# A change to a kernel

A Trainium2 kernel in Tile for eight cores. Each change is traced through the code before it is run; then its result is given, and at the end why.

## The inputs

From the reference program:

~~~python
kernel_name = 'mk_adaln_d2_jaxref_r8_8f2392'
~~~

The reference program's inputs, by name, type and shape, before any split over the cores:

~~~text
L0_attn_hidden_states: bfloat16 [1, 2048, 128]
L0_attn_Wq: bfloat16 [128, 128]
L0_attn_bq: bfloat16 [128]
L0_attn_Wk: bfloat16 [128, 128]
L0_attn_bk: bfloat16 [128]
L0_attn_Wv: bfloat16 [128, 128]
L0_attn_bv: bfloat16 [128]
L0_attn_Wo: bfloat16 [128, 128]
L0_attn_bo: bfloat16 [128]
L0_ffn_Wg: bfloat16 [128, 8]
L0_ffn_bg: bfloat16 [8]
L0_ffn_W1: bfloat16 [8, 128, 512]
L0_ffn_b1: bfloat16 [8, 512]
L0_ffn_W2: bfloat16 [8, 512, 128]
L0_ffn_b2: bfloat16 [8, 128]
L0_c: bfloat16 [1, 128]
L0_wmod: bfloat16 [128, 768]
L1_attn_slope_rate: bfloat16 [8, 1, 1]
L1_attn_qkvu_w: bfloat16 [512, 128]
L1_attn_qkvu_b: bfloat16 [512]
L1_attn_out_w: bfloat16 [128, 128]
L1_attn_out_b: bfloat16 [128]
L1_attn_theta: bfloat16 [8, 1, 16]
L1_ffn_router_W: bfloat16 [128, 15]
L1_ffn_router_b: bfloat16 [15]
L1_ffn_sW1: bfloat16 [128, 128]
L1_ffn_sb1: bfloat16 [128]
L1_ffn_sW2: bfloat16 [128, 128]
L1_ffn_sb2: bfloat16 [128]
L1_ffn_eW1: bfloat16 [15, 128, 128]
L1_ffn_eb1: bfloat16 [15, 128]
L1_ffn_eW2: bfloat16 [15, 128, 128]
L1_ffn_eb2: bfloat16 [15, 128]
L1_c: bfloat16 [1, 128]
L1_wmod: bfloat16 [128, 768]
~~~

## The kernel

This version passes the check below. Parts that the changes do not touch are left out, as marked.

~~~python
import numpy as np
import concourse.bass as bass
from concourse import mybir
f32 = mybir.dt.float32
bf = mybir.dt.bfloat16
A = mybir.AluOpType
AF = mybir.ActivationFunctionType
X = mybir.AxisListType.X
G8 = [list(range(8))]
T = 2048
def input_shard_spec():
    return {}
def _coef():
    i = np.arange(128)[:, None]
    a = np.arange(16)[None, :]
    co = np.zeros((8, 2, 128, 16))
    for r in range(1, 8):
        th = 2 * np.pi * ((r * (128 * a + i)) % T) / T
        co[r, 0] = np.cos(th)
        co[r, 1] = -np.sin(th)
    co[0, 0] = (a % 2 == 0) * np.ones((128, 1))
    co[0, 1] = (a % 2 == 1) * np.ones((128, 1))
    return co
def _tables():
# ... lines 25 to 70 left out
    for s in range(8):
# ... lines 72 to 77 left out
        ts[s, :, 34] = -msp
        ts[s, :, 35] = 1.0 if s == 0 else 0.0
        ts[s, :, 36] = 256.0 * s
        for R in range(8):
            ts[s, :, 40 + R] = 1.0 if R < s else 0.0
            ts[s, :, 48 + R] = 1.0 if R > s else 0.0
    full = np.concatenate([ts, t1.reshape(8, 128, 512), tb.reshape(8, 128, 512), tu.reshape(8, 128, 516),
                           ti.reshape(8, 128, 512), tf.reshape(8, 128, 512)], axis=2)
    return np.ascontiguousarray(full.astype(np.float32))
def _consts():
# ... lines 88 to 90 left out
    nrow = np.tile(np.arange(256.0)[None, :], (128, 1))
# ... lines 92 to 102 left out
def kernel(tc, ins, outs):
    nc = tc.nc
    out = outs[0]
    I = ins
    tab_d = nc.inline_tensor(_tables(), name="tab_d")
    con_d = nc.inline_tensor(_consts(), name="con_d")
    V, S, P, PE = nc.vector, nc.scalar, nc.gpsimd, nc.tensor
    SYNC = mybir.DependencyInfo(mybir.DependencyClass.Sync, mybir.DependencyReason.DATA)
    def after(a, b):
        tc.add_manual_dep(a.ins, b.ins.name, SYNC, reason="order")
    with tc.sbuf_pool(name="sb", bufs=1) as sb, tc.psum_pool(name="pp", bufs=1) as pp, tc.manual_schedule():
        def t(shape, dt=f32, name=None):
            return sb.tile(shape, dt, name=name)
        def ps(dt=f32, tag="ps"):
            return pp.tile([128, 512 if dt == f32 else 1024], dt, tag=tag, name=tag, bufs={"ps": 5, "pr": 2, "dm": 1}[tag])
        def pr(dt=f32):
            return ps(dt, "pr")
        oneb = t([128, 512], bf, "oneb")
        V.memset(oneb[:], 1.0)
# ... lines 122 to 132 left out
        def padded(n):
            zo[0] += n
            return zp[:, (zo[0] - n) // 2:zo[0] // 2].bitcast(bf)
# ... lines 136 to 148 left out
        def warm(n, cols=512):
            for _ in range(n):
                PE.matmul(dm[:, 0:cols], lhsT=oneb[:, 0:128], rhs=oneb[:, 0:cols], start=True, stop=True)
        def load(name, ap, shape, eng=nc.sync, dt=bf):
            w = t(shape, dt, "w_" + name)
            eng.dma_start(out=w[:], in_=ap)
            return w
        def col(n):
            return I[n].rearrange("(c o) -> c o", o=1)
        def row(n):
            return I[n].rearrange("(o c) -> o c", o=1)
# ... lines 160 to 165 left out
        nc.scalar.dma_start(out=xs[:, 1, :], in_=xv[bass.ds(pida, 1), 1].rearrange("o S j c -> (o S) j c"))
        c0 = load("c0", I["L0_c"].rearrange("o c -> c o"), [128, 1], nc.gpsimd)
        con = t([128, 133 + 192 + 128 + 256 + 512], f32, "con")
        nc.gpsimd.dma_start(out=con[:, 0:133], in_=con_d[:, 0:133])
        Wq = load("wq", I["L0_attn_Wq"][:, :], [128, 128], nc.gpsimd)
        Wk = load("wk", I["L0_attn_Wk"][:, :], [128, 128], nc.gpsimd)
        wm0 = load("wm0", I["L0_wmod"][:, :], [128, 768], nc.gpsimd)
        Wv = load("wv", I["L0_attn_Wv"][:, :], [128, 128], nc.gpsimd)
        c1 = load("c1", I["L1_c"].rearrange("o c -> c o"), [128, 1], nc.gpsimd)
        NT = 64 + 512 + 512 + 516 + 512 + 512
        tab = t([128, NT], f32, "tab")
# ... lines 177 to 201 left out
        def loads_spectrum(ev_):
            ds = [nc.sync.dma_start(out=con[:, 133:709], in_=con_d[:, 133:709]),
                  nc.sync.dma_start(out=tab[:, 1604:2116], in_=tabp[:, 1604:2116]),
                  nc.sync.dma_start(out=tab[:, 2116:2628], in_=tabp[:, 2116:2628])]
            after(ds[0], ev_)
# ... lines 207 to 247 left out
        def bnt(nm):
            return t([128, 2, 6], f32, nm + "st"), t([128, 2, 2], f32, nm + "mv")
        def bnst(xin, sm_, b):
            V.bn_stats(sm_[0][:, b, :], xin[:, b, :])
        def bnag(sm_):
            for b in range(2):
                V.bn_aggr(sm_[1][:, b, :], sm_[0][:, b, :])
            return sm_[1]
        def stats(xin, nm):
            sm_ = bnt(nm)
            for b in range(2):
                bnst(xin, sm_, b)
            return bnag(sm_)
        def rstd(rr, src, eps):
            S.activation(rr[:], src, AF.Ln, bias=eps[:])
            return S.activation(rr[:], rr[:], AF.Exp, scale=-0.5)
        def zcol(zout, xin, mv, rr, b):
            V.tensor_scalar(zout[:, b, :], in0=xin[:, b, :], scalar1=mv[:, b, 0:1],
                            scalar2=rr[:, b:b + 1], op0=A.subtract, op1=A.mult)
        def exchange(dst, src, pat, kind="rearrange"):
            with tc.collective(replica_groups=G8, shared_outs=[dst], sems=1) as cc:
                (r,) = cc.sems
                inc = cc.remote_dma_broadcast_einops(dst, src, remote_sem=r, **{kind: pat})
                cc.wait_inc(r, inc, acquire=[dst])
        def hilo(dst, src):
            V.tensor_copy(dst[:, :, 0], src)
            V.tensor_tensor(dst[:, :, 1], in0=src, in1=dst[:, :, 0], op=A.subtract)
        def mod_cols_pe(hl, wm):
            pm = pr()
            for j in range(6):
                PE.matmul(pm[:, 2 * j:2 * j + 2], lhsT=wm[:, 128 * j:128 * j + 128], rhs=hl[:, 0, :], start=True, stop=True)
            return pm
        def mod_cols(pm, nm):
            mc = t([128, 6], f32, nm + "mc")
            V.tensor_reduce(mc[:], pm[:, 0:12].rearrange("p (j k) -> p j k", k=2), axis=X, op=A.add)
            mcv = mc[:].rearrange("p (a b) -> p a b", b=3)[:, :, 1]
            V.tensor_scalar(mcv, in0=mcv, scalar1=1.0, scalar2=None, op0=A.add)
            return mc
        def gate_rows_pe(hl, wm, nm):
            prw = pr()
            for n_, j in enumerate((2, 5)):
                for k in range(2):
                    PE.matmul(prw[:, 128 * n_:128 * n_ + 128], lhsT=hl[:, 0, k:k + 1].to_broadcast([128, 128]),
                              rhs=wm[:, 128 * j:128 * j + 128], start=(k == 0), stop=(k == 1))
            g = t([128, 256], f32, nm + "g")
            S.copy(g[:], prw[:, 0:256])
            return g
        def gate_rows(g, nm, lo=0, hi=256):
            sg = t([128, 256], f32, nm + "sg")[:, lo:hi]
            ng = t([128, 256], f32, nm + "ng")[:, lo:hi]
            g = g[:, lo:hi]
            V.tensor_scalar(sg, in0=g, scalar1=0.0, scalar2=2.0, op0=A.is_ge, op1=A.mult)
            V.tensor_scalar(ng, in0=g, scalar1=-1.0, scalar2=0.25, op0=A.mult, op1=A.max)
            V.tensor_tensor(g, in0=g, in1=ng, op=A.max)
            V.scalar_tensor_tensor(g, in0=sg, scalar=-1.0, in1=g, op0=A.add, op1=A.mult)
# ... lines 303 to 322 left out
        py = [ps(), ps()]
# ... lines 324 to 331 left out
        mc0 = mod_cols(mod_cols_pe(hl0, wm0), "m0")
        pt = pr(bf)
        for n_, w in enumerate((Wq, Wk)):
            PE.transpose(pt[:, 128 * n_:128 * n_ + 128], w[:], identb[:])
# ... lines 336 to 342 left out
        for n_, w in enumerate((Wq, Wk, Wv)):
            PE.matmul(pb[:, 2 * n_:2 * n_ + 2], lhsT=w[:], rhs=sah[:, 0, :], start=True, stop=True)
        gr0 = gate_rows_pe(hl0, wm0, "m0")
        GT = t([128, 128], f32, "GT")
# ... lines 347 to 349 left out
        for n_, bb_ in enumerate((bq, bk, bv)):
# ... lines 351 to 358 left out
        for d in range(2):
            P.tensor_copy(thd[:, :, :, d, :].rearrange("p g h d -> p (g h) d"), theta[:].rearrange("p (a d) -> p a d", d=16))
        P.tensor_copy(sld[:].rearrange("p g h d -> p (g h) d"), slope[:].unsqueeze(2).to_broadcast([1, 8, 32]))
        px = [ps(), ps()]
        for q in range(2):
# ... lines 364 to 369 left out
        pp_ = [ps(), ps()]
        ptv = pr(bf)
        PE.transpose(ptv[:, 0:128], Wv[:], identb[:])
        S.copy(wT[:, 2], ptv[:, 0:128])
        pu = pr()
        for q in range(2):
            PE.matmul(pp_[q][:, 0:128], lhsT=GT[:], rhs=Xs[:, 128 * q:128 * q + 128], start=True, stop=True)
            if q == 0:
# ... lines 378 to 381 left out
                gr0a = gr0[:, 0:128]
                V.tensor_scalar(g0sg[:], in0=gr0a, scalar1=0.0, scalar2=2.0, op0=A.is_ge, op1=A.mult)
                V.tensor_scalar(g0ng[:], in0=gr0a, scalar1=-1.0, scalar2=0.25, op0=A.mult, op1=A.max)
                V.tensor_copy(Xs[:, 128:256], px[1][:, 0:128])
        TP = t([128, 2, 256], f32, "TP")
        def cross(q):
            V.scalar_tensor_tensor(TP[:, q].rearrange("p (a b) -> p a b", a=2), in0=pp_[q][:, 0:128].unsqueeze(1).to_broadcast([128, 2, 128]),
                                   scalar=mc0[:, 1:2], in1=Xs[:, 128 * q:128 * q + 256].rearrange("p (a b) -> p a b", a=2), op0=A.mult, op1=A.mult)
        cross(0)
# ... lines 391 to 393 left out
        E_ = t([128, 1], f32, "E_")
        V.scalar_tensor_tensor(E_[:], in0=Xs[:, 128:129], scalar=um[:, 0:1], in1=um[:, 1:2], op0=A.mult, op1=A.add)
        pS = ps()
        def csum(o, n, w, src, first=False, last=False):
            PE.matmul(pS[:, o:o + n], lhsT=w[:], rhs=src, start=first, stop=last, skip_group_check=True)
# ... lines 399 to 402 left out
        csum(257, 1, onef, E_[:], last=True)
        pg2 = pr()
        PE.matmul(pg2[:, 128:256], lhsT=wT[:, 2, :], rhs=Wo[:], start=True, stop=True)
        for k in range(2):
# ... lines 407 to 411 left out
        V.tensor_tensor(gr0a, in0=gr0a, in1=g0ng[:], op=A.max)
        V.scalar_tensor_tensor(gr0a, in0=g0sg[:], scalar=-1.0, in1=gr0a, op0=A.add, op1=A.mult)
        U = t([128, 2], f32, "U")
# ... lines 415 to 426 left out
        g0n = t([128, 128], f32, "g0n")
        P.tensor_scalar(g0s[:], in0=gr0b, scalar1=0.0, scalar2=None, op0=A.is_ge)
        P.tensor_scalar(g0n[:], in0=gr0b, scalar1=-0.25, scalar2=None, op0=A.min)
        P.tensor_scalar(gr0b, in0=gr0b, scalar1=0.25, scalar2=None, op0=A.max)
# ... lines 431 to 458 left out
        S.copy(thes[:, 8:16], pth[:, 8:16])
        pY = pr()
        PE.matmul(pY[:, 0:128], lhsT=Xs[:, 0:128], rhs=Wvo[:], start=True, stop=True)
        PE.matmul(pY[:, 128:256], lhsT=Xs[:, 128:256], rhs=Wvo[:], start=True, stop=False)
# ... lines 463 to 470 left out
        V.tensor_tensor(borow[:], in0=bo[:], in1=gr0[0:1, 0:128], op=A.mult)
        pbo = pr()
        PE.matmul(pbo[:, 0:128], lhsT=onef[0:1, :], rhs=borow[:], start=True, stop=True)
        warm(4)
# ... lines 475 to 478 left out
        MAG = 12582912.0
# ... lines 480 to 487 left out
        def gate_w(W, mc, n, nm):
            wgm = t([128, n], f32, nm + "wgm")
            V.tensor_scalar(wgm[:], in0=W[:], scalar1=mc[:, 4:5], scalar2=None, op0=A.mult)
            return wgm
        def gate_bias(psc, sbh, W, brow, n):
            for b in range(2):
                o = psc[:, 16 * b:16 * b + n]
                PE.matmul(o, lhsT=oneb[:, 0:128], rhs=brow[:], start=(b == 0), stop=False, skip_group_check=True)
                for k in range(2):
                    PE.matmul(o, lhsT=sbh[:, 0, k:k + 1].to_broadcast([128, 128]), rhs=W[:], start=False, stop=False, skip_group_check=True)
        def top24(dst, src, w):
            V.max(dst[:, 0:8], src)
            V.match_replace(w[:, 0, :], in_to_replace=dst[:, 0:8], in_values=src, imm_value=-3e38)
            V.max(dst[:, 8:16], w[:, 0, :])
            V.match_replace(w[:, 1, :], in_to_replace=dst[:, 8:16], in_values=w[:, 0, :], imm_value=-3e38)
            V.max(dst[:, 16:24], w[:, 1, :])
        v24 = t([8, 24], f32, "v24")
        top24(v24, pT[0:8, 0:256], t([8, 2, 256], f32, "w16"))
        vx = t([8, 8, 24], f32, "vx")
        V.tensor_tensor(vx[:], in0=v24[:].unsqueeze(1).to_broadcast([8, 8, 24]),
                        in1=ddiag[0:8, :].rearrange("p (a b) -> p a b", a=8), op=A.mult)
        V.scalar_tensor_tensor(yB[:, 128:256], in0=pY[:, 0:128], scalar=tsm[:, 32:33], in1=yB[:, 128:256], op0=A.mult, op1=A.subtract)
        pF = ps()
        PE.matmul(pF[:, 0:192], lhsT=onef[0:8, :], rhs=vx[:].rearrange("p a b -> p (a b)"), start=True, stop=True)
        xsb = t([128, 2, 128], f32, "xsb")
        V.tensor_tensor(xsb[:], in0=pbo[:, 0:128].unsqueeze(1).to_broadcast([128, 2, 128]), in1=xs[:], op=A.add)
        pm1 = mod_cols_pe(hl1, wm1)
        gr1 = gate_rows_pe(hl1, wm1, "m1")
# ... lines 516 to 518 left out
        wsel = t([128, 16], f32, "wsel")
        V.scalar_tensor_tensor(wsel[:], in0=acs[:], scalar=g24[:, 21:22], in1=acs[:], op0=A.is_ge, op1=A.mult)
        yw = t([128, 2], f32, "yw")
        jk = t([128, 2, 16], f32, "jk")
# ... lines 523 to 553 left out
        wkvu = t([128, 384], bf, "wkvu")
        pq = pr(bf)
        for g in range(4):
            PE.transpose(pq[:, 128 * g:128 * g + 128], qw[:, g, :], identb[:])
        psc = pr()
        gate_bias(psc, sbh0, Wg, bg, 8)
        warm(3)
# ... lines 561 to 563 left out
        wg2 = [P.tensor_tensor(W2[:, k, 2 * e2:2 * e2 + 2, :], in0=W2[:, k, 2 * e2:2 * e2 + 2, :],
                               in1=gr0[:, 128:256].unsqueeze(1).to_broadcast([128, 2, 128]), op=A.mult)
               for k in range(2) for e2 in range(4)]
        P.tensor_tensor(b2[0:8], in0=b2[0:8], in1=gr0[0:8, 128:256], op=A.mult)
# ... lines 568 to 576 left out
        for k in range(2, 4):
            for e2 in range(4):
                P.tensor_tensor(W2[:, k, 2 * e2:2 * e2 + 2, :], in0=W2[:, k, 2 * e2:2 * e2 + 2, :],
                                in1=gr0[:, 128:256].unsqueeze(1).to_broadcast([128, 2, 128]), op=A.mult)
        S.activation(thes[:, 2:4], thes[:, 2:4], AF.Exp)
        S.activation(thes[:, 8:16], thes[:, 8:16], AF.Exp)
# ... lines 583 to 585 left out
        def norm_T(xin, sm_, mc, js, jc, nm, fill, want_z=True, mid=None):
# ... lines 587 to 589 left out
            if not want_z:
                S.preload_act_table_set("silu_and_others")
            z = t([128, 2, 128], f32 if want_z else bf, nm + "z")
            hT = t([128, 256], bf, nm + "hT")
            zT = t([128, 256], f32, nm + "zT") if want_z else None
            pz = [ps(), ps()] if want_z else [ps(bf), ps(bf)]
            if mid:
                mid()
# ... lines 598 to 616 left out
        def fill2():
            for b in range(2):
                warm(1)
                PE.matmul(pac[:, 128 * b:128 * b + 128], lhsT=ident, rhs=x1[:, b, :], start=(b == 0), stop=False, skip_group_check=True)
            warm(3)
# ... lines 622 to 626 left out
        V.tensor_reduce(m8[:], scv, axis=X, op=A.max)
        V.tensor_tensor(oh[:, :, 0:8], in0=scv, in1=m8[:].unsqueeze(2).to_broadcast([128, 2, 8]), op=A.is_ge)
        pmk = [ps(bf), pr(bf), pr(bf)]
        for e in range(8):
            q_, o_ = (0, 0) if e < 2 else (1, 512) if e < 4 else (2, 1024)
            for b in range(2):
                PE.transpose(pmk[q_][:, 256 * e + 128 * b - o_:256 * e + 128 * b + 128 - o_],
                             oh[:, b, e:e + 1].to_broadcast([128, 128]), identb[:])
        xm = t([128, 8, 256], bf, "xm")
        mk1 = t([128, 4, 128], bf, "mk1")
        pmT = ps(bf)
        for q_ in range(4):
            o_ = 512 if q_ == 3 else 0
            V.tensor_tensor(xm[:, 2 * q_:2 * q_ + 2, :], in0=h2T[:].unsqueeze(1).to_broadcast([128, 2, 256]),
                            in1=pmk[min(q_, 2)][:, o_:o_ + 512].rearrange("p (a b) -> p a b", a=2), op=A.mult)
        Wrm = t([128, 15], f32, "Wrm")
# ... lines 643 to 647 left out
        def w1(k, e):
            if e == 8:
                PE.matmul(ph[k][:, 0:256], lhsT=b1[:, 128 * k:128 * k + 128], rhs=mT[:], start=False, stop=True)
            else:
                PE.matmul(ph[k][:, 0:256], lhsT=W1[:, e, 128 * k:128 * k + 128], rhs=xm[:, e, :], start=(e == 0), stop=False)
        for e in range(6):
# ... lines 654 to 678 left out
        for k in range(4):
            V.tensor_tensor(hm[:, k], in0=hr[:, k, 128:256].unsqueeze(1).to_broadcast([128, 4, 128]), in1=mk1[:], op=A.mult)
        ohf = t([128, 2, 8], f32, "ohf")
        V.tensor_copy(ohf[:], oh[:, :, 0:8])
# ... lines 683 to 686 left out
        P.tensor_tensor(eb2[0:16], in0=eb2[0:16], in1=gr1[0:16, 128:256], op=A.mult)
        for n2 in range(4):
            P.tensor_tensor(eW2[:, 4 * n2:4 * n2 + 4], in0=eW2[:, 4 * n2:4 * n2 + 4],
                            in1=gr1[:, 128:256].unsqueeze(1).to_broadcast([128, 4, 128]), op=A.mult)
        x2 = t([128, 2, 128], f32, "x2")
        yms = t([128, 2, 8, 128], bf, "yms")
        for b in range(2):
            PE.matmul(pac[:, 128 * b:128 * b + 128], lhsT=mT[:, 128 * b:128 * b + 128], rhs=b2[:], start=False, stop=False, skip_group_check=True)
        def w2(py_, b, eh, k, first, last):
            PE.matmul(py_[:], lhsT=hr[:, k, 128 * b:128 * b + 128],
                      rhs=W2[:, k, 4 * eh:4 * eh + 4, :].rearrange("p a b -> p (a b)"), start=first, stop=last)
        def mask_y(py_, b, e0, n):
            V.tensor_tensor(yms[:, b, e0:e0 + n, :], in0=py_.rearrange("p (a b) -> p a b", b=128),
                            in1=ohf[:, b, e0:e0 + n].unsqueeze(2).to_broadcast([128, n, 128]), op=A.mult)
        def add_y(b, es_, last):
            for e in es_:
                PE.matmul(pac[:, 128 * b:128 * b + 128], lhsT=identb[:], rhs=yms[:, b, e, :], start=False,
                          stop=(last and e == 7), skip_group_check=True)
        pyo = [ps(), ps(), ps()]
        for n_, (b, eh) in enumerate(((0, 0), (0, 1), (1, 0))):
# ... lines 707 to 711 left out
        for d in range(2):
            V.tensor_copy(qbd[0:1, :, :, :, d, :].rearrange("p a g h d -> p (a g h) d"), qb[0:1, 0:256].rearrange("p (a d) -> p a d", d=16))
        V.tensor_tensor(obr[0:1], in0=ob[:], in1=gr1[0:1, 0:128], op=A.mult)
        coefS = t([128, 8, 2], f32, "coefS")
        for g in range(2):
            V.scalar_tensor_tensor(coefS[:, :, g], in0=tsm[:, 40:48], scalar=es[:, g:g + 1], in1=tsm[:, 48:56], op0=A.mult, op1=A.add)
        for k in range(3):
            for e in range(4):
                PE.matmul(pac[:, 128:256], lhsT=hm[:, k, e, :], rhs=W2[:, k, 4 + e, :], start=False, stop=False, skip_group_check=True)
        add_y(0, range(8), True)
        add_y(1, range(4), False)
        for e in range(4):
            PE.matmul(pac[:, 128:256], lhsT=hm[:, 3, e, :], rhs=W2[:, 3, 4 + e, :], start=False, stop=(e == 3), skip_group_check=True)
        S.copy(x2[:].rearrange("p a b -> p (a b)"), pac[:, 0:256])
        xc = t([128, 2, 128], f32, "xc")
        exchange(xc[:].rearrange("p a b -> p (a b)"), x2[:].rearrange("p a b -> p (a b)"), "R (S p) f -> S (R p) f")
        pqk = [ps(), ps()]
        pk = pr()
        pvu = pr()
        dm = ps(tag="dm")
        ptr = ps(bf)
        def fill3():
            for b in range(2):
                for g in range(2):
                    PE.transpose(ptr[:, 256 * b + 128 * g:256 * b + 128 * g + 128], trig[:, g, 128 * b:128 * b + 128], identb[:])
            PE.transpose(ptr[:, 512:640], ow[:], identb[:])
            PE.transpose(ptr[:, 640:768], eb1[:], identb[:])
            warm(3)
            for b in range(2):
                PE.matmul(pk[:, 128 * b:128 * b + 128], lhsT=oneb[:, 0:128], rhs=qb[:, 128:256], start=(b == 0), stop=False, skip_group_check=True)
            for b in range(2):
                PE.matmul(pvu[:, 256 * b:256 * b + 256], lhsT=oneb[:, 0:128], rhs=qb[:, 256:512], start=(b == 0), stop=False, skip_group_check=True)
            for n_, a_ in enumerate((1, 0)):
                for g in range(2):
                    PE.matmul(pqk[n_][:, 256 * g:256 * g + 256], lhsT=qbd[:, a_, g].rearrange("p h d e -> p (h d e)"), rhs=oneb[:, 0:256],
                              start=(g == 0), stop=False, skip_group_check=True)
            warm(3)
        mv3 = bnt("l3")
        for b in range(2):
            bnst(xc, mv3, b)
        owT = t([128, 128], bf, "owT")
        eb1T = t([128, 16], f32, "eb1T")
        trigT = t([128, 2, 8, 2, 16], bf, "trigT")
        def mid3():
            fill3()
            V.tensor_copy(trigT[:].rearrange("p b h c d -> p (b h c d)"), ptr[:, 0:512])
            V.tensor_tensor(owT[:], in0=ptr[:, 512:640], in1=gr1[:, 0:128], op=A.mult)
            V.tensor_copy(eb1T[:], ptr[:, 640:656])
        _, h3T = norm_T(xc, mv3, mc1, 0, 1, "l3", lambda: None, want_z=False, mid=mid3)
        for b in range(2):
            PE.matmul(pk[:, 128 * b:128 * b + 128], lhsT=h3T[:, 128 * b:128 * b + 128], rhs=wkvu[:, 0:128], start=False, stop=True, skip_group_check=True)
        for b in range(2):
            PE.matmul(pvu[:, 256 * b:256 * b + 256], lhsT=h3T[:, 128 * b:128 * b + 128], rhs=wkvu[:, 128:384], start=False, stop=True, skip_group_check=True)
        for n_, a_ in enumerate((1, 0)):
            for g in range(2):
                o = pqk[n_][:, 256 * g:256 * g + 256]
                PE.matmul(o, lhsT=wqk[:, a_, g].rearrange("p h d e -> p (h d e)"), rhs=h3T[:], start=False, stop=True, skip_group_check=True)
        vb = t([128, 2, 128], bf, "vb")
        skt = t([128, 2, 128], bf, "skt")
        kt = t([128, 2, 2, 128], bf, "kt")
        S.activation(skt[:], pk[:, 0:256].rearrange("p (a b) -> p a b", a=2), AF.Silu)
        S.copy(vb[:], pvu[:].rearrange("p (a b) -> p a b", a=2)[:, :, 0:128])
        V.tensor_tensor(kt[:].rearrange("p b g (h c d) -> p (b g h) c d", c=2, d=16), in0=skt[:].rearrange("p b (h d) -> p (b h) d", d=16).unsqueeze(2).to_broadcast([128, 16, 2, 16]),
                        in1=trigT[:].rearrange("p b h c d -> p (b h) c d"), op=A.mult)
        qk = t([128, 2, 2, 256], bf, "qk")
        sgm = t([128, 2, 2, 256], bf, "sgm")
        for n_ in range(2):
            S.activation(sgm[:, n_], pqk[n_][:].rearrange("p (a b) -> p a b", a=2), AF.Silu)
        S.preload_act_table_set("natural_log_exp_and_others")
        psm = ps()
        pst = psm[:, 64:128]
        warm(1)
        def state(o, b, g, h, first, last):
            PE.matmul(o, lhsT=kt[:, b, g, 32 * h:32 * h + 32], rhs=vb[:, b, 64 * g + 16 * h:64 * g + 16 * h + 16], start=first, stop=last, skip_group_check=True)
        for g in range(2):
            for h in range(4):
                for b in range(2):
                    state(psm[32 * h:32 * h + 32, 16 * g:16 * g + 16], b, g, h, b == 0, b == 1)
        for b in range(2):
            for g in range(2):
                for h in range(4):
                    state(pst[32 * h:32 * h + 32, 32 * b + 16 * g:32 * b + 16 * g + 16], b, g, h, True, True)
        warm(3)
        smine = t([128, 32], f32, "smine")
        V.tensor_copy(smine[:], psm[:, 0:32])
        own = t([128, 2, 32], f32, "own")
        sall = t([128, 8, 32], f32, "sall")
        exchange(sall[:], smine[:], "R p f -> S p R f", "repeat")
        for n_ in range(2):
            V.tensor_tensor(qk[:, n_], in0=sgm[:, n_], in1=trig[:], op=A.mult)
        em = t([128, 4, 2, 2, 128], bf, "em")
        er = t([128, 3, 512], bf, "er")
        ub = t([128, 2, 128], f32, "ub")
        pes = []
        for h in range(4):
            pe_ = ps()
            for g in range(2):
                for b in range(2):
                    PE.matmul(pe_[:, 256 * g + 128 * b:256 * g + 128 * b + 128], lhsT=qk[32 * h:32 * h + 32, 0, g, 128 * b:128 * b + 128],
                              rhs=qk[32 * h:32 * h + 32, 1, g, 128 * b:128 * b + 128], start=True, stop=True)
            pes.append(pe_)
            if h:
                S.copy(er[:, h - 1, :], pe_[:])
        def emul(h):
            src = er[:, h - 1, :] if h else pes[h][:]
            V.tensor_tensor(em[:, h], in0=src.rearrange("p (g b n) -> p g b n", g=2, b=2),
                            in1=msk[:, h].unsqueeze(2).to_broadcast([128, 2, 2, 128]), op=A.mult)
        emul(0)
        V.tensor_copy(own[:, 0, :], pst[:, 32:64])
        V.tensor_tensor(own[:, 1, :].rearrange("p (g f) -> p g f", g=2), in0=pst[:, 0:32].rearrange("p (g f) -> p g f", g=2),
                        in1=es.unsqueeze(2).to_broadcast([128, 2, 16]), op=A.mult)
        for h in range(1, 3):
            emul(h)
        for b in range(2):
            S.copy(ub[:, b, :], pvu[:, 256 * b + 128:256 * b + 256])
        sc = t([128, 8, 32], f32, "sc")
        P.tensor_tensor(sc[:].rearrange("p r (g f) -> p (r g) f", g=2), in0=sall[:].rearrange("p r (g f) -> p (r g) f", g=2),
                        in1=coefS[:].rearrange("p r g -> p (r g)").unsqueeze(2).to_broadcast([128, 16, 16]), op=A.mult)
        for n_ in (4, 2):
            P.tensor_tensor(sc[:, 0:n_], in0=sc[:, 0:n_], in1=sc[:, n_:2 * n_], op=A.add)
        sfin = t([128, 2, 32], bf, "sfin")
        V.tensor_tensor(sc[:, 0], in0=sc[:, 0], in1=sc[:, 1], op=A.add)
        V.tensor_tensor(sfin[:], in0=sc[:, 0:1].to_broadcast([128, 2, 32]), in1=own[:], op=A.add)
        sbd = t([128, 4, 4, 16], bf, "sbd")
        V.tensor_tensor(sbd[:], in0=sfin[:].rearrange("p b (g f) -> p (b g) f", g=2).unsqueeze(2).to_broadcast([128, 4, 4, 16]),
                        in1=bmask.unsqueeze(1).unsqueeze(3).to_broadcast([128, 4, 4, 16]), op=A.mult)
        emul(3)
        x3 = t([128, 2, 128], f32, "x3")
        yb = t([128, 2, 128], bf, "yb")
        ms = t([128, 2], f32, "ms")
        sq = t([128, 2, 128], f32, "sq")
        yT = t([128, 256], bf, "yT")
        pob = pr()
        PE.matmul(pob[:, 0:128], lhsT=oneb[:, 0:128], rhs=obr[:], start=True, stop=True)
        xcb = t([128, 2, 128], f32, "xcb")
        for b in range(2):
            S.activation(xcb[:, b, :], pob[:, 0:128], AF.Copy)
        P.tensor_tensor(xcb[:], in0=xcb[:], in1=xc[:], op=A.add)
        pout = [ps(), ps()]
        warm(3)
        def intra(h):
            for b in range(2):
                for g in range(2):
                    PE.matmul(pout[b][:, 64 * g + 16 * h:64 * g + 16 * h + 16], lhsT=em[:, h, g, b, :],
                              rhs=vb[:, b, 64 * g + 16 * h:64 * g + 16 * h + 16], start=(h == 0 and g == 0), stop=(h == 3 and g == 1), skip_group_check=True)
        for h in range(3):
            intra(h)
            warm(1)
        for b in range(2):
            for g in range(2):
                PE.matmul(pout[b][:, 64 * g:64 * g + 64], lhsT=qk[:, 1, g, 128 * b:128 * b + 128],
                          rhs=sbd[:, 2 * b + g].rearrange("p h d -> p (h d)"), start=False, stop=False, skip_group_check=True)
        intra(3)
        for b in range(2):
            V.tensor_tensor(yb[:, b, :], in0=pout[b][:, 0:128], in1=ub[:, b, :], op=A.mult)
            S.activation(sq[:, 1 - b, :], pout[1 - b][:, 0:128], AF.Square, scale=float(128 ** -0.5), accum_out=ms[:, 1 - b:2 - b])
        rstd(ms, ms[:], eps6)
        warm(1)
        px3 = [ps(), ps()]
        for b in range(2):
            pyT = pr(bf)
            PE.transpose(pyT[:, 0:128], yb[:, b, :], identb[:])
            V.tensor_copy(yT[:, 128 * b:128 * b + 128], pyT[:, 0:128])
            warm(1)
        for b in range(2):
            PE.matmul(px3[b][:, 0:128], lhsT=yT[:, 128 * b:128 * b + 128], rhs=owT[:], start=True, stop=True)
        mv4 = bnt("l4")
        for b in range(2):
            V.scalar_tensor_tensor(x3[:, b, :], in0=px3[b][:, 0:128], scalar=ms[:, b:b + 1], in1=xcb[:, b, :], op0=A.mult, op1=A.add)
        for b in range(2):
            bnst(x3, mv4, b)
        pl = ps()
        pa1 = ps()
        pa2 = ps()
        pacc = [pa1[:, 0:128], pa2[:, 0:128]]
        def acc_(b, lhsT, rhs, start=False, stop=False):
            PE.matmul(pacc[b], lhsT=lhsT, rhs=rhs, start=start, stop=stop, skip_group_check=True)
        def fill4():
            warm(3)
            for b in range(2):
                for a_ in range(2):
                    acc_(b, perm[:, a_, b, :], x3[:, a_, :], start=(a_ == 0))
            gate_bias(pl, sbh1, rW, rb, 15)
            warm(2)
        z4T, h4T = norm_T(x3, mv4, mc1, 3, 4, "l4", fill4)
        for b in range(2):
            PE.matmul(pl[:, 16 * b:16 * b + 15], lhsT=z4T[:, 128 * b:128 * b + 128], rhs=Wrm[:], start=False, stop=(b == 1), skip_group_check=True)
        hs = t([128, 16, 256], bf, "hs")
        hh = t([128, 16, 256], bf, "hh")
        order = [15, 14] + list(range(14))
        phh = {}
        def up(n2):
            p_ = ps(tag="dm" if n2 % 4 == 2 else "ps")
            phh[n2] = p_
            for n_, e in enumerate(order[2 * n2:2 * n2 + 2]):
                PE.matmul(p_[:, 256 * n_:256 * n_ + 256], lhsT=eW1[:, e, :], rhs=h4T[:], start=True, stop=True)
        def relu(n2, n_):
            e = order[2 * n2 + n_]
            src = phh[n2][:, 256 * n_:256 * n_ + 256]
            d = hs if e == 15 else hh
            if (n2 in (1, 2, 4, 6) and n_ == 1) or e == 13:
                V.tensor_scalar(d[:, e, :], in0=src, scalar1=eb1T[:, e:e + 1], scalar2=0.0, op0=A.add, op1=A.max)
            else:
                S.activation(d[:, e, :], src, AF.Relu, bias=eb1T[:, e:e + 1])
        up(0)
        n8 = t([128, 2, 8], f32, "n8")
        nm_ = t([128, 2], f32, "nm_")
        ex = t([128, 2, 16], f32, "ex")
        sm = t([128, 2], f32, "sm")
        top3 = t([128, 2, 15], f32, "top3")
        lgv = pl[:, 0:32].rearrange("p (b f) -> p b f", b=2)
        for b in range(2):
            V.max(n8[:, b, :], lgv[:, b, 0:15])
        V.tensor_scalar(nm_[:], in0=n8[:, :, 0], scalar1=-1.0, scalar2=None, op0=A.mult)
        for b in range(2):
            S.activation(ex[:, b, 0:15], lgv[:, b, 0:15], AF.Exp, bias=nm_[:, b:b + 1], accum_out=sm[:, b:b + 1])
        V.tensor_tensor(top3[:], in0=lgv[:, :, 0:15], in1=n8[:, :, 2:3].to_broadcast([128, 2, 15]), op=A.is_ge)
        relu(0, 0)
        relu(0, 1)
        V.reciprocal(sm[:], sm[:])
        for b in range(2):
            V.scalar_tensor_tensor(cw[:, b, 0:15], in0=ex[:, b, 0:15], scalar=sm[:, b:b + 1], in1=top3[:, b, :], op0=A.mult, op1=A.mult)
        cT = t([128, 256], bf, "cT")
        pcb = {}
        def bc(n2):
            es_ = order[2 * n2:2 * n2 + 2]
            if n2 >= 5:
                V.tensor_tensor(hs[:, es_[0]:es_[0] + 2, :], in0=hh[:, es_[0]:es_[0] + 2, :], in1=cb[:, es_[0] - 8:es_[0] - 6, :], op=A.mult)
                return
            pc = pr(bf)
            for n_, e in enumerate(es_):
                if e == 15:
                    continue
                for b in range(2):
                    PE.transpose(pc[:, 256 * n_ + 128 * b:256 * n_ + 128 * b + 128], cw[:, b, e:e + 1].to_broadcast([128, 128]), identb[:])
            if n2 == 0:
                V.tensor_tensor(hs[:, 14, :], in0=hh[:, 14, :], in1=pc[:, 256:512], op=A.mult)
            else:
                V.tensor_tensor(hs[:, es_[0]:es_[0] + 2, :], in0=hh[:, es_[0]:es_[0] + 2, :], in1=pc[:, 0:512].rearrange("p (a b) -> p a b", a=2), op=A.mult)
        def pairs(ap):
            return ap.rearrange("p (t b) -> p b t", b=2)
        def down(n2):
            for n_, e in enumerate(order[2 * n2:2 * n2 + 2]):
                for b in range(2):
                    acc_(b, pairs(hs[:, e, :])[:, b, :], eW2[:, e, :], stop=(n2 == 7 and n_ == 1))
        for n2 in (1, 2):
            up(n2)
            for n_ in range(2):
                relu(n2, n_)
        pcT = pr(bf)
        for b in range(2):
            PE.transpose(pcT[:, 128 * b:128 * b + 128], cw[:, b, :], identb[:])
        bc(0)
        V.tensor_copy(cT[:], pcT[:, 0:256])
        cb = t([128, 6, 256], bf, "cb")
        for e in range(8, 14):
            nc.sync.dma_start(out=cb[:, e - 8, :], in_=cT[e:e + 1, :].unsqueeze(1).to_broadcast([1, 128, 256]))
        bc(1)
        for n2 in range(8):
            if n2 + 3 < 8:
                up(n2 + 3)
                for n_ in range(2):
                    relu(n2 + 3, n_)
            if n2 == 3:
                for b in range(2):
                    acc_(b, pairs(cT[:])[:, b, :], eb2[:])
            down(n2)
            if n2 + 2 < 8:
                bc(n2 + 2)
        x4 = t([128, 2, 128], bf, "x4")
        S.copy(x4[:, 0, :], pacc[0])
        V.tensor_copy(x4[:, 1, :], pacc[1])
        every = t([128, 8, 2, 128], bf, "every")
        qs = [slice(0, 32), slice(32, 64), slice(64, 96), slice(96, 112), slice(112, 128)]
        with tc.collective(replica_groups=G8, shared_outs=[every[hp] for hp in qs], sems=5) as cc:
            for h, hp in enumerate(qs):
                cc.remote_dma_broadcast_einops(every[hp].rearrange("p r a b -> p r (a b)"), x4[hp].rearrange("p a b -> p (a b)"),
                                               remote_sem=cc.sems[h], repeat="R p f -> S p R f")
            for h, hp in enumerate(qs):
                cc.wait_inc(cc.sems[h], 16, acquire=[every[hp]])
        ov = out[0].rearrange("(r p b) c -> p r (b c)", r=8, b=2)
        for h, hp in enumerate(qs):
            (nc.scalar if h % 2 else nc.sync).dma_start(out=ov[hp], in_=every[hp].rearrange("p r a b -> p r (a b)"))
~~~

## The check

Each version is built for the chip and then run in the instruction-level simulator with its race detector on. The run must end, and the outputs must be finite and agree with the reference within bounds. A version can fail by a data race, a semaphore race, a deadlock, NaN or inf, wrong values, a read of memory that it has not written, or a refusal by the build. The simulator fills memory that was never written with NaN and refuses most reads of bytes that still belong to an earlier tile. Tile gives a tile its slot at its first write; tiles of one tag take their slots in the order in which the code first writes them, while other ready work may be reordered; a deadlock over slots is found when the kernel is built.

## Change 1, to the kernel above

~~~diff
--- before.py
+++ after.py
@@ -909,7 +909,7 @@
             e = order[2 * n2 + n_]
             src = phh[n2][:, 256 * n_:256 * n_ + 256]
             d = hs if e == 15 else hh
-            if (n2 in (1, 2, 4, 6) and n_ == 1) or e == 13:
+            if e in (14, 1, 5, 9, 13):
                 V.tensor_scalar(d[:, e, :], in0=src, scalar1=eb1T[:, e:e + 1], scalar2=0.0, op0=A.add, op1=A.max)
             else:
                 S.activation(d[:, e, :], src, AF.Relu, bias=eb1T[:, e:e + 1])
@@ -923,9 +923,9 @@
         for b in range(2):
             V.max(n8[:, b, :], lgv[:, b, 0:15])
         V.tensor_scalar(nm_[:], in0=n8[:, :, 0], scalar1=-1.0, scalar2=None, op0=A.mult)
+        V.tensor_tensor(top3[:], in0=lgv[:, :, 0:15], in1=n8[:, :, 2:3].to_broadcast([128, 2, 15]), op=A.is_ge)
         for b in range(2):
             S.activation(ex[:, b, 0:15], lgv[:, b, 0:15], AF.Exp, bias=nm_[:, b:b + 1], accum_out=sm[:, b:b + 1])
-        V.tensor_tensor(top3[:], in0=lgv[:, :, 0:15], in1=n8[:, :, 2:3].to_broadcast([128, 2, 15]), op=A.is_ge)
         relu(0, 0)
         relu(0, 1)
         V.reciprocal(sm[:], sm[:])
@@ -958,14 +958,14 @@
             up(n2)
             for n_ in range(2):
                 relu(n2, n_)
-        pcT = pr(bf)
+        pcT = ps(bf)
         for b in range(2):
             PE.transpose(pcT[:, 128 * b:128 * b + 128], cw[:, b, :], identb[:])
+        V.tensor_copy(cT[:], pcT[:, 0:256])
         bc(0)
-        V.tensor_copy(cT[:], pcT[:, 0:256])
         cb = t([128, 6, 256], bf, "cb")
         for e in range(8, 14):
-            nc.sync.dma_start(out=cb[:, e - 8, :], in_=cT[e:e + 1, :].unsqueeze(1).to_broadcast([1, 128, 256]))
+            (nc.gpsimd if e % 2 else nc.sync).dma_start(out=cb[:, e - 8, :], in_=cT[e:e + 1, :].unsqueeze(1).to_broadcast([1, 128, 256]))
         bc(1)
         for n2 in range(8):
             if n2 + 3 < 8:
~~~

### Trace

1. The diff, hunk by hunk.
 - `relu`: the test that selects VectorE becomes `e in (14, 1, 5, 9, 13)`. It touches `hh`, `hs`, `eb1T` and the `phh` banks.
 - `top3` moves ahead of the two `ex` activations. It touches `pl`, `n8` and `top3`.
 - `pcT` changes from tag `pr` (2 slots) to tag `ps` (5 slots). The `cT` copy moves before `bc(0)`.
 - The six `cb` loads alternate: odd e on `nc.gpsimd`, even e on `nc.sync`.

2. The `relu` engines. `order` is 15, 14, 0, 1, ..., 13.
 - Before: n2 in 1, 2, 4, 6 with n_=1 gives e = 1, 3, 7, 11, plus 13. Now the set is 14, 1, 5, 9, 13, again five on VectorE.
 - First trip: `relu(0, 0)` is e=15 on ScalarE into `hs`; `relu(0, 1)` is e=14 on VectorE into `hh[:, 14, :]`. Middle trip n2=3: e=4 on ScalarE, e=5 on VectorE. Last trip n2=7: e=12 on ScalarE, e=13 on VectorE.
 - Both forms compute max(x + bias, 0). The VectorE form takes one PSUM input and a `[128, 1]` fp32 scalar and writes bf16 to SBUF, which is legal.
 - Every e is still written exactly once, before its `bc` or `down` read.

3. Do the two engines collide in one bank? `phh[0]` is now read by both. The Trainium skill's PSUM page says that even two reads of one bank and quadrant by different engines collide. Tile tracks these bank accesses and serializes the pair. Its semaphores close this.

4. `top3` reads `lgv` and `n8[:, :, 2:3]`. Both `V.max` calls write all of `n8` earlier on the same path. `nm_` comes before it and is unaffected. The activations read `pl` and write `ex` and `sm`, while `top3` writes its own tile, so the values do not change. The shared `pl` bank is ordered as in step 3. ScalarE waits for `top3`, and `top3` needs nothing from ScalarE's `ex`, so no cycle forms.

5. Can `pcT` starve in tag `ps`? `pl`, `pa1`, `pa2` and the two `pz` tiles of `norm_T` come first: five slots. (Part of `norm_T` is left out.) `pa1` and `pa2` hold theirs to the end, leaving three.
 - `up(0)` and `up(1)` use two slots, freed from `pz` once evacuated, or from `pl`. `up(2)` uses `dm`, since 2 % 4 == 2.
 - `pcT` takes the third slot, or the one from `up(0)`. `pl` is free after `top3` and the two `ex`, and the `cw` input needs those results anyway. `relu(0, *)` stands before `cw` and needs only `up(0)`.
 - `up(3)` then needs a slot from `up(0)` or `up(1)`, whose relus are already written, or from `pcT`, whose reader is the single `V.tensor_copy(cT[:], ...)`. `up(4)`, `up(5)` and `up(7)` follow earlier relus; `up(6)` takes `dm` after `relu(2, *)`.
 - No release depends on a later PE write of the same tag. The build has no cycle to find here.

6. Tag `pr` now serves `pob`, two `pyT`, then `bc(0)` to `bc(4)`. `bc(1)` needs a slot freed by a `pyT` copy or by the `bc(0)` multiply. One tile fewer competes. The tile `ps(bf)` is `[128, 1024]` bf16, one 2 KiB bank as with `pr`, so the transposes keep offsets 0 and 128.

7. The copy order. PE writes both `pcT` halves before `cT` reads columns 0 to 255. `bc(0)` reads `hh[:, 14, :]` and its own `pc[:, 256:512]`, both written. It does not touch `cT`, so swapping the two VectorE instructions changes no value.

8. The `cb` loads on `nc.gpsimd`: e = 9, 11, 13. Is the operand legal there? Source and destination are both bf16 and both in SBUF, with a stride-zero source in one partition row and 128 destination partitions. The Trainium skill's DMA page allows a source to repeat and reserves only transpose for the hardware queues. About 128 row copies of 512 bytes per load are few for the ring.
 - Each load writes a distinct `cb[:, e - 8, :]`. `bc(5)` reads indices 0 and 1, `bc(6)` 2 and 3, `bc(7)` 4 and 5, each pair now from two queues. Tile places a wait for each load of the pair, so issue order between queues is not relied on.
 - The loads wait on `cT`, which needs nothing from later GpSimd work. The printed GpSimd neighbour before them is the `xcb` add, an earlier input of `x3`, so no cycle arises.

9. Weighing. No step produced a fault. The riskiest new access is `pcT` in tag `ps`, closed by the `cT` copy and the early relus that release slots before `up(3)`. Next is the pair of queues feeding `cb`, closed by Tile's tracked waits before `bc(5)`. The forecast is a pass.

Verdict before the run: it passes the check (chance of passing: 88 in 100).

### Result

The version passed the check.

## Why change 1 passed

A near version was refused by the build:

~~~text
ValueError: I-1080: neuron-cc cannot compile the DMA traced at kernel.py:1088. Its destination access pattern on cb_1079 is [[256, 6], [1536, 128], [1, 256]] ([step, count] in elements, after Bass reshaped it to match the other side), starting at element 0. Dim 0 has a step of 256, but dim 0 on SB visits partitions, which are 1536 elements apart in this tensor. To stay inside one partition, make that partition dim 0 with a count of 1 and put the steps in later dims, for example tile[p : p + 1, :].rearrange("o (a b) -> o a b", b=...). To visit several partitions, step a multiple of 1536 elements, or issue one DMA for each step of dim 0.
~~~

From that version to this one:

~~~diff
--- before.py
+++ after.py
@@ -965,5 +965,6 @@
         bc(0)
         cb = t([128, 6, 256], bf, "cb")
-        nc.sync.dma_start(out=cb[:].rearrange("p e f -> e p f"), in_=cT[8:14, :].unsqueeze(1).to_broadcast([6, 128, 256]))
+        for e in range(8, 14):
+            (nc.gpsimd if e % 2 else nc.sync).dma_start(out=cb[:, e - 8, :], in_=cT[e:e + 1, :].unsqueeze(1).to_broadcast([1, 128, 256]))
         bc(1)
         for n2 in range(8):
~~~

The place where this change could most easily have broken is the six `cb` loads, which the change splits over two queues; their destination `cb[:, e - 8, :]` stays as in the kernel above. `cb` is a `[128, 6, 256]` tile, so a partition holds 6 × 256 = 1536 elements.

The near version filled it with one transfer whose destination was `cb[:].rearrange("p e f -> e p f")`. Its access pattern is `[[256, 6], [1536, 128], [1, 256]]`. Dim 0 steps 256 elements, inside a partition, while the partition step of 1536 sits in dim 1. The message gives the rule: dim 0 on SBUF visits partitions and, to visit several, must step a multiple of 1536. The Trainium skill's DMA page agrees that the partition comes from dim 0 only.

In the passing version `for e in range(8, 14)` moves e out of the pattern. The destination `cb[:, e - 8, :]` has the 128 partitions first and a run of 256 elements after them; the source is the single row `cT[e:e + 1, :]`, repeated. Each load fills one of the indices 0 to 5. The choice `nc.gpsimd if e % 2 else nc.sync` changes only the issuing queue, and Tile makes `bc(5)` to `bc(7)` wait for both loads of their pair.

On a chip. No chip run of this version is shown, and a pass in the simulator leaves that open.

The trace in hindsight. The forecast was right. Step 8 decided it: it examined the `cb` loads for operands, written indices and queue waits. It noted "128 destination partitions" but did not test which dim of the access pattern steps the partitions, the rule that refused the near version.

Recounted: e = 1, 3, 7, 11, 13 on VectorE before; five `ps` slots; five `pr` tiles from `bc(0)` to `bc(4)`; 512 bytes a row; `cb` pairs 0–1, 2–3, 4–5.

Step 5 rested partly on the left-out lines of `norm_T`. The result settles its doubt about slots, and the legality of the `nc.gpsimd` loads for the build.

To carry over. When a DMA that fills one SBUF tile is merged or split, write out the destination's [step, count] list and check that dim 0 steps whole partition rows (here 1536 elements); a rearrange that puts an in-partition dim first is refused.
